# Moving part of the patch-sum pooling from the Vector engine to TensorE identity matmuls in the steps that run without expert tiles

A Trainium2 kernel in raw Bass, reviewed for correctness before it was run.

## The reference

~~~python
import numpy as np
import jax
import jax.numpy as jnp
def _softmax(x, axis=-1):
    return jax.nn.softmax(x, axis=axis)
def _gelu(x):
    return jax.nn.gelu(x, approximate=True)
def _silu(x):
    return jax.nn.silu(x)
def _sigmoid(x):
    return jax.nn.sigmoid(x)
def _layernorm(x, axis=-1, eps=1e-05):
    m = jnp.mean(x, axis=axis, keepdims=True)
    v = jnp.var(x, axis=axis, keepdims=True)
    return (x - m) / jnp.sqrt(v + eps)
def _scatter_add(tgt, idx, src, axis=0):
    return tgt.at[idx].add(src)
def _segment_sum(src, seg, n):
    return jax.ops.segment_sum(src, seg, n)
kernel_name = 'mk_vit_tower_d1_tok_img768_r4_7cfedf'
def setup_inputs(seed: int=0):
    np.random.seed(seed)
    _w = jnp.asarray
    def _rec_inputs():
        import jax
        import jax.numpy as jnp
        _rk = jax.random.key(seed)
        x = -0.000147625 + 0.999875 * jax.random.normal(jax.random.fold_in(_rk, 1), (64, 12, 224, 224), jnp.float32)
        return x
    x = _rec_inputs()
    def _L0_tok_setup():
        import jax, jax.numpy as jnp
        import numpy as np
        IMG = 224
        PATCH = 16
        EMBED = 192
        C = 12
        B = 64
        key = jax.random.key(seed)
        k1, k2 = jax.random.split(key)
        x = jax.random.normal(k1, (B, C, IMG, IMG), dtype=jnp.float32)
        channel_weights = jax.random.normal(k2, (C, EMBED), dtype=jnp.float32)
        return {'x': x, 'channel_weights': channel_weights}
    _L0_tok_all = _L0_tok_setup()
    _L0_tok_in = {k: v for k, v in _L0_tok_all.items() if k in ('channel_weights',)}
    del _L0_tok_all
    def _L0_attn_setup():
        import jax, jax.numpy as jnp
        import numpy as np
        import math
        DIM = 192
        NUM_HEADS = 12
        HEAD_DIM = DIM // NUM_HEADS
        ORDER = 2
        SCALE = HEAD_DIM ** (-0.5)
        key = jax.random.key(seed)
        ks = jax.random.split(key, 5)
        B, N, C = (8, 256, DIM)
        x = jax.random.normal(ks[0], (B, N, C), dtype=jnp.float32)
        w_qkv = jax.random.normal(ks[1], (C, 3 * C), dtype=jnp.float32) * C ** (-0.5)
        w_proj = jax.random.normal(ks[2], (C, C), dtype=jnp.float32) * C ** (-0.5)
        b_proj = jax.random.normal(ks[3], (C,), dtype=jnp.float32) * 0.02
        return {'x': x, 'w_qkv': w_qkv, 'w_proj': w_proj, 'b_proj': b_proj}
    _L0_attn_all = _L0_attn_setup()
    _L0_attn_in = {k: v for k, v in _L0_attn_all.items() if k in ('w_qkv', 'w_proj', 'b_proj')}
    del _L0_attn_all
    def _L0_ffn_setup():
        import jax, jax.numpy as jnp
        import numpy as np
        E, C, F, K = (8, 192, 768, 2)
        key = jax.random.key(seed)
        k0, k1, k2, k3 = jax.random.split(key, 4)
        B, T = (8, 512)
        return {'x': jax.random.normal(k0, (B, T, C), jnp.float32), 'router_w': jax.random.normal(k1, (E, C), jnp.float32) * 0.02, 'w1': jax.random.normal(k2, (E, C, F), jnp.float32) * 0.02, 'b1': jnp.zeros((E, F), jnp.float32), 'w2': jax.random.normal(k3, (E, F, C), jnp.float32) * 0.02, 'b2': jnp.zeros((E, C), jnp.float32)}
    _L0_ffn_all = _L0_ffn_setup()
    _L0_ffn_in = {k: v for k, v in _L0_ffn_all.items() if k in ('router_w', 'w1', 'b1', 'w2', 'b2')}
    del _L0_ffn_all
    return {'x': x, 'L0_tok_channel_weights': _L0_tok_in['channel_weights'], 'L0_attn_w_qkv': _L0_attn_in['w_qkv'], 'L0_attn_w_proj': _L0_attn_in['w_proj'], 'L0_attn_b_proj': _L0_attn_in['b_proj'], 'L0_ffn_router_w': _L0_ffn_in['router_w'], 'L0_ffn_w1': _L0_ffn_in['w1'], 'L0_ffn_b1': _L0_ffn_in['b1'], 'L0_ffn_w2': _L0_ffn_in['w2'], 'L0_ffn_b2': _L0_ffn_in['b2']}
def reference(x, L0_tok_channel_weights, L0_attn_w_qkv, L0_attn_w_proj, L0_attn_b_proj, L0_ffn_router_w, L0_ffn_w1, L0_ffn_b1, L0_ffn_w2, L0_ffn_b2):
    import jax
    import jax.numpy as jnp
    def _L0_tok_ref(x, channel_weights):
        import jax, jax.numpy as jnp
        import numpy as np
        IMG = 224
        PATCH = 16
        EMBED = 192
        C = 12
        B = 64
        Bb, Cc, H, W = x.shape
        K = PATCH
        n = H // K
        pooled = x.reshape(Bb, Cc, n, K, n, K).sum(axis=(3, 5))
        out = jnp.einsum('bcij,ce->bije', pooled, channel_weights)
        return out.reshape(Bb, n * n, EMBED)
    def _L0_attn_ref(x, w_qkv, w_proj, b_proj):
        import jax, jax.numpy as jnp
        import numpy as np
        import math
        DIM = 192
        NUM_HEADS = 12
        HEAD_DIM = DIM // NUM_HEADS
        ORDER = 2
        SCALE = HEAD_DIM ** (-0.5)
        B, N, C = x.shape
        H, Dh = (NUM_HEADS, HEAD_DIM)
        qkv = (x @ w_qkv).reshape(B, N, 3, H, Dh)
        qkv = jnp.transpose(qkv, (2, 0, 3, 1, 4))
        q, k, v = (qkv[0], qkv[1], qkv[2])
        q = q * SCALE
        qk = jnp.einsum('bhnd,bhmd->bhnm', q, k)
        attn = jnp.ones_like(qk)
        x_power = qk
        for i in range(1, ORDER + 1):
            attn = attn + x_power / math.factorial(i)
            if i < ORDER:
                x_power = x_power * qk
        attn = jax.nn.relu(attn)
        attn = attn / jnp.sum(attn, axis=-1, keepdims=True)
        out = jnp.einsum('bhnm,bhmd->bhnd', attn, v)
        out = jnp.transpose(out, (0, 2, 1, 3)).reshape(B, N, C)
        return out @ w_proj + b_proj
    def _L0_ffn_ref(x, router_w, w1, b1, w2, b2):
        import jax, jax.numpy as jnp
        import numpy as np
        E, C, F, K = (8, 192, 768, 2)
        B, T, Cc = x.shape
        flat = x.reshape(-1, Cc)
        logits = flat @ router_w.T
        probs = jax.nn.softmax(logits.astype(jnp.float32), axis=-1)
        top_w, top_i = jax.lax.top_k(probs, K)
        top_w = (top_w / top_w.sum(-1, keepdims=True)).astype(x.dtype)
        out = jnp.zeros_like(flat)
        for e in range(E):
            w_e = jnp.sum(top_w * (top_i == e), axis=-1)[:, None]
            h = jax.nn.gelu(flat @ w1[e] + b1[e], approximate=False)
            out = out + w_e * (h @ w2[e] + b2[e])
        return out.reshape(B, T, Cc)
    h = _L0_tok_ref(x, L0_tok_channel_weights)
    h = h + _L0_attn_ref(_layernorm(h, axis=-1), L0_attn_w_qkv, L0_attn_w_proj, L0_attn_b_proj)
    h = h + _L0_ffn_ref(_layernorm(h, axis=-1), L0_ffn_router_w, L0_ffn_w1, L0_ffn_b1, L0_ffn_w2, L0_ffn_b2)
    return h
_drawn_inputs = setup_inputs
def setup_inputs(seed=0):
    import zlib
    import numpy as np
    out = dict(_drawn_inputs(seed))
    spreads = {'L0_ffn_b1': (0.0, 0.8), 'L0_ffn_b2': (0.0, 2.0)}
    factors = {'L0_attn_w_qkv': 8.0,
     'L0_attn_w_proj': 8.0,
     'L0_attn_b_proj': 172.344,
     'L0_ffn_router_w': 8.0,
     'L0_ffn_w1': 8.0,
     'L0_ffn_w2': 8.0}
    for name, (base, spread) in spreads.items():
        noise = np.random.default_rng([zlib.crc32(name.encode()), seed]).standard_normal(out[name].shape)
        drawn = base * np.exp(spread * noise) if base else spread * noise
        out[name] = jnp.asarray(drawn.astype(out[name].dtype))
    for name, factor in factors.items():
        out[name] = (out[name] * factor).astype(out[name].dtype)
    return out
~~~

## The kernel before

This version passed the check below.

Parts that the change does not touch are left out, as marked.

~~~python
from contextlib import ExitStack
import numpy as np
import concourse.bass as bass
from concourse import mybir
ALU = mybir.AluOpType
ACT = mybir.ActivationFunctionType
F32 = mybir.dt.float32
F32R = mybir.dt.float32r
BF16 = mybir.dt.bfloat16
I32 = mybir.dt.int32
U32 = mybir.dt.uint32
AX = mybir.AxisListType
B, C, IMG, PATCH = 64, 12, 224, 16
G = IMG // PATCH
NTOK = G * G
E = 192
HEADS, HD = 12, 16
NE, FF = 8, 768
EPS = 1e-5
IPS = 4
STEPS = B // IPS
TOK = NTOK // 2
NT = 2 * IPS
EIGHTH = PATCH * PATCH // 8
GROUPS = IPS * C // 16
NSUM = GROUPS * NTOK
U = C + 1
NF = U * (U + 1) // 2
FOFF = [sum(U - a for a in range(i)) for i in range(U)]
HV = HD + 1
NV = HEADS * HV
ATT = E + U
KA = (ATT + 1) // 2
KB = ATT - KA
RES = E + NE
ROW = E + NE + 1
T = 512
TP = T // 128
MC = FF // 128
KH = E // 2
KB1 = E - 128
HF = FF // 2
FB = 5
TOKENS = B * NTOK
CAP = TOKENS + T
IDLE = NE * CAP
CHUNKS = 14
XSLOTS = 7
HALVES = 2
SUMS = NSUM // (CHUNKS * HALVES)
TILES_PER_STEP = 3
PRO = 4
WIDE = 4
MIDDLE = (STEPS - PRO + WIDE) * TILES_PER_STEP
SURE = (STEPS - PRO + 2) * TILES_PER_STEP
TU = TP // 2
TAIL = 3
TILES = MIDDLE + TAIL * TILES_PER_STEP
def halves_left():
    left = (2 * TOKENS - T * SURE + NE * (128 * TU - 1)) // (128 * TU)
    for _ in range(SURE, MIDDLE):
        left = max(left - 2, min(left, NE) - 1)
    return left
for _s in range(PRO, STEPS):
    assert 2 * NTOK * IPS * _s - T * (TILES_PER_STEP * (_s - PRO + 1) + 1) > NE * (T - 1)
# ... lines 66 to 68 left out
_C = {}
_W = 0
for _n, _w in (("ident", 128), ("mixinit", 2 * IPS * C), ("spread", IPS * C), ("block", IPS * C),
               ("self", 2 * NF), ("selg", 4 * NF),
               ("e00", U), ("wvinit", NV), ("iota", NE), ("base", NE), ("ids", NT),
# ... lines 74 to 76 left out
CONSTS = _W
def constants():
    c = np.zeros((128, CONSTS), np.float32)
    def put(name, a, rows):
        o, w = _C[name]
        c[:rows, o:o + w] = np.asarray(a, np.float32).reshape(rows, w)
    put("ident", np.eye(128), 128)
    w = IPS * C
    put("mixinit", np.eye(w, 2 * w), w)
    put("spread", np.tile(np.eye(C), (1, IPS)), C)
    put("block", np.kron(np.eye(IPS), np.ones((C, C))), w)
    first = np.zeros((U, NF))
    second = np.zeros((U, NF))
    once = np.ones(NF)
    for i in range(U):
        for k in range(i, U):
            f = FOFF[i] + k - i
            first[i, f] = second[k, f] = 1
            if i == k:
                once[f] = 0.5
    put("self", np.concatenate([first * once, second], 1), U)
    put("selg", np.concatenate([first * once, second, second * once, first], 1), U)
    e00 = np.zeros((U, U))
    e00[0, 0] = 1
    put("e00", e00, U)
    wv = np.zeros((U, HEADS, HV))
    wv[0, :, HD] = 1
    put("wvinit", wv, U)
    put("iota", np.tile(np.arange(NE), (128, 1)), 128)
    put("base", np.tile(np.arange(NE) * CAP, (128, 1)), 128)
    t = np.arange(NT)
    put("ids", (t % IPS) * NTOK + (t // IPS) * TOK + np.arange(TOK)[:, None], TOK)
    put("tri", np.arange(TOK)[:, None] < np.where(np.arange(128) < TOK, np.arange(128), 0), TOK)
    pad = np.arange(TOKENS, TOKENS + T, dtype=np.int32).reshape(128, TP)
    return c, pad
STEP_ALONE = """S3 P P P P P P P P P P P P P P P P S4 S5 P P S6.0 S6.1 P S6.2 P S6.3 S7.0 P P S7.1 P P S8.0 P S8.1 P S8.2 P P S8.3
    T1 S10 T2 R V.0 V.1 S11 V.2 V.3 S9 Q0 Q1 Q2 Q3""".split()
ORDER = [
    """S1 M2 S2 P P L J P N0 N1 N2 X0 M3 W0 X1 S3 N3 P Z0 P P S4 B P M4 M5 W1 P P Z1 P P P Y N4 S5 N5""".split(),
    """M0 M1 M2 X0 S6.0 P S6.1 N0 N1 S6.2 P <I M3 X1 N2 P N3 W0 P S6.3 S7.0 <F H3 <A S7.1 Z0 P P S8.0 L B M4 M5 J S8.1 P P
       W1 P Z1 P""".split(),
    """M0 S8.2 S8.3 S10 R <F <A P <N4 <N5 <Y M1 M2 <I W0 V.0 S11 N0 P X0 Z0 M3 V.1 N1 V.2 N2 P X1 S9 V.3 W1 M4 Q0 Q1 Q2
       I P L B Q3 Z1 P P M5""".split(),
    """M0 <Y <N3 <N4 <N5 <J M1 H6 <F <A""".split(),
]
LAST = """S3 P P P P P P P P P P S4 S5 P P P G0 S6.0 S6.1 S6.2 S6.3 S7.0 P S7.1 P G4 P P S8.0 S8.1 S8.2 S8.3 S10
    R V.0 V.1 V.2 P V.3 P P P S11 P G2 G1 S9 Q0 P Q1 Q2 Q3 P G3 P P P P""".split()
TAIL_ORDER = [
    """N0 M2 X0 W0 Z0 M3 X1 L B J N1 M4 M5 W1 Z1""".split(),
    """M0 M1 <N2 <Y M2 <N3 <N4 <N5 <I N0 N1 X0 M3 L B X1 N2 J M4 I W0 Z0 W1 Z1 M5 <F <A N3 N4 N5""".split(),
    """M0 <Y <F <A M1 M2 X0 W0 Z0 N0 M3 X1 N1 M4 M5 N2 L B J F A N3 N4 I W1 Z1 N5 Y""".split(),
    """M0 M1""".split(),
]
PARTS = CHUNKS * HALVES
LOW_BY_DVE = (0, 1, 2)
assert STEP_ALONE.count("P") == sum(o.count("P") for o in ORDER) == LAST.count("P") == PARTS
def vit_layer(nc, x, cw, w_qkv, w_proj, b_proj, router, w1, b1, w2, b2, consts, padids, out):
    rows_d = nc.dram_tensor("rows_d", [IDLE + T, ROW], F32, kind="Internal").ap()
    b2_d = nc.dram_tensor("b2_d", [NE, 3, E], BF16, kind="Internal").ap()
    with ExitStack() as ctx:
        def sb(name, shape, dt=F32):
            return ctx.enter_context(nc.sbuf_tensor(name, shape, dt))
        def sem(name):
            return ctx.enter_context(nc.semaphore(name))
        ps = ctx.enter_context(nc.psum_tensor("ps", [128, 8, 512], F32))
        cst = sb("cst", [128, CONSTS])
        tri = sb("tri", [TOK, 128], BF16)
        ones = sb("ones", [128, 128], BF16)
        mix = cst[0:IPS * C, _C["mixinit"][0]:_C["mixinit"][0] + 2 * IPS * C]
        small = sb("small", [C, 4])
        smallr = sb("smallr", [NE, 4])
        resA = sb("resA", [KA, RES])
        resB = sb("resB", [KB, RES])
        score = sb("score", [NF, HEADS, NF])
        b2s = sb("b2s", [NE, 3, E], BF16)
        pad = sb("pad", [128, TP, ROW])
        padi = sb("padi", [128, TP], I32)
        xbuf = sb("xbuf", [128, XSLOTS, HALVES, SUMS, EIGHTH])
        red = sb("red", [128, NSUM])
        mixg = sb("mixg", [128, GROUPS, 2 * IPS * C])
        prod = sb("prod", [TOK, NT, C])
        var1 = sb("var1", [TOK, NT])
        rstd1 = sb("rstd1", [TOK, NT])
        newton = sb("newton", [TOK, 2, NT])
        phi = sb("phi", [TOK, NT, NF])
        gts = sb("gts", [U, IPS, NF])
        phiT = sb("phiT", [NF, NT * TOK])
        gws = sb("gws", [NF, IPS, NV])
# ... lines 165 to 213 left out
        def part_of(t):
            flat = t.rearrange("p a b -> p (a b)") if len(t.shape) == 3 else t.rearrange("p a b c -> p (a b c)")
            used = [0]
            def view(rows, *dims):
# ... lines 218 to 220 left out
                names = " ".join("abc"[:len(dims)])
                return v.rearrange(f"p ({names}) -> p {names}", **{k: d for k, d in zip("abc", dims)})
            return view
        in_hid, in_xr = part_of(hid[:]), part_of(xr[:])
        repeat = in_hid(IPS * C, IPS * C * 8)
# ... lines 226 to 232 left out
        gram, cwT, rtT = in_xr(C, C + IPS * C), in_xr(KH, 2, U), in_xr(KH, 2, NE)
        pos = prod[:].rearrange("p t c -> p (t c)")[:, 0:NT * NE]
        bmat = ys[0:U].rearrange("p a n e -> p (a n e)")[:, 0:HEADS * 2 * NF].rearrange("p (h f) -> p h f", h=HEADS)
        wqkv = w1r[0:KH].rearrange("p b q a f -> p (b q a f)")[:, 0:2 * 3 * E].rearrange("p (a f) -> p a f", a=2)
        def const(name, rows=128):
            o, w = _C[name]
            return cst[0:rows, o:o + w]
        d_cst, d_cw, d_w, d_b2, d_pad = sem("d_cst"), sem("d_cw"), sem("d_w"), sem("d_b2"), sem("d_pad")
        d_x = [sem(f"d_x{i}") for i in range(XSLOTS)]
        d_h1, d_scat, d_add = sem("d_h1"), sem("d_scat"), sem("d_add")
        d_rows = [sem(f"d_rows{i}") for i in range(3)]
        d_w1 = [sem(f"d_w1_{i}") for i in range(3)]
        d_late = [sem(f"d_late{i}") for i in range(3)]
        d_w2 = sem("d_w2")
        SETUP = {
            "pool": ["zeros", "fills", "pad"],
            "dve": ["copies", "cwc", "router", "cwT", "rtT", "gram", "wide", "mix", "mixg", "b2", "amat"]
                   + [f"score{h}" for h in range(HEADS)] + ["score"],
            "act": ["resT", "logits", "values", "qk", "bmat"] + [f"factors{h}" for h in range(HEADS)],
            "pe": ["turned", "gram", "wide", "blocks", "mixg", "turned_res", "logits", "values", "qk", "amat", "bmat"]
                  + [f"factors{h}" for h in range(HEADS)],
        }
        s_set = {e: sem(f"set_{e}") for e in SETUP}
        def given(engine, name, ins):
            ins.then_inc(s_set[engine], 1)
        def set_wait(eng, engine, name):
            eng.wait_ge(s_set[engine], SETUP[engine].index(name) + 1)
        s_dve = sem("dve_step")
        s_dvs = sem("dve_setup")
        s_dvp = sem("dve_pick")
        s_dvg = sem("dve_gate")
        s_pooled = sem("pooled")
        s_mix = sem("mix_ready")
        s_phi = sem("phi_ready")
        s_g, s_phT = sem("moments_ready"), sem("phiT_turned")
        s_gts, s_phTs = sem("moments_copied"), sem("phiT_copied")
        s_gw, s_gws = sem("gw_ready"), sem("gw_copied")
        s_u, s_us = sem("u_ready"), sem("u_copied")
        s_num, s_att = sem("num_ready"), sem("att_ready")
        s_turn, s_tA, s_tB = sem("att_turned"), sem("attT_by_act"), sem("attT_by_dve")
        s_res, s_h1 = sem("residual_ready"), sem("residual_copied")
        s_gap, s_th, s_norm = sem("gap_ready"), sem("tanh_ready"), sem("rows_normalised")
        s_mask, s_rank = sem("mask_ready"), sem("rank_ready")
        s_slots = sem("slots_ready")
        s_pick = sem("tile_picked")
        s_free = sem("adds_landed")
        s_idx = sem("row_numbers_kept")
        s_xt, s_xa, s_xd = sem("rows_turned"), sem("xT_by_act"), sem("xT_by_dve")
        s_w1h, s_w1l = sem("w1_high_ready"), sem("w1_low_ready")
        s_h, s_hT = sem("hidden_ready"), sem("hidden_gelu")
        s_n, s_y, s_ys = sem("chunk_added"), sem("y_ready"), sem("y_scaled")
        s_gate = sem("gate_ready")
        s_avail = sem("lists_counted")
        s_waits = sem("waits_passed")
        s_ends = sem("list_ends_ready")
        NUMB, TURN, RESB = (1, 2, 0, 1), (2, 0, 1, 2), (0, 1, 2, 0)
        USES = ("M0", "M1", "M2", "X0", "M3", "X1", "M4", "M5")
        def bank(b, name):
            return 3 + (len(USES) * b + USES.index(name)) % 3
        in_tail = [False]
        at_end = [False]
        rank_bank, lone = [2], [False]
        def groups(j):
            if isinstance(j, int):
                return TP if j < MIDDLE else TU
            return TU if in_tail[0] else TP
        def ybank(g, b, n):
            return 6 + n // 2 if g == TP else (0, 6, 7)[b % 3]
        def yout(g, b, n):
            return ps[:, ybank(g, b, n), (n % 2) * E:(n % 2 + 1) * E]
        def adds_before(j):
            if groups(j) == TP:
                return j * (16 * TP) + 16 * TP
            return (j - MIDDLE) * (16 * TU) + 16 * TP * (MIDDLE + 1)
        def factors(h):
            return ps[0:NF, 3 + h % FB, 0:4 * NF].rearrange("p (a b f) -> p b a f", a=2, b=2)
        now = [0, -1]
        def loads_to(ahead, each):
            return (now[0] + (now[1] + ahead) // TILES_PER_STEP) * each + each
        wv3 = const("wvinit", U).rearrange("p (h v) -> p h v", h=HEADS)
        outv = out[0:TOKENS].rearrange("(b h p) e -> b p h e", h=2, p=TOK)
        def tiles_do(eng, handlers, s=None, i=None, with_tiles=True, with_step=True, pooling=True, last=False):
            part = 0
            lone[0] = not with_tiles and not last
            rank_bank[0] = 6 if lone[0] else 2
            lists = [LAST if last else STEP_ALONE]
            if with_tiles:
                lists = TAIL_ORDER if at_end[0] else ORDER
            for b, names in enumerate(lists):
                for name in names:
                    before = name[0] == "<"
                    if name[before] in "LBJHFMWZXNYAI":
                        if with_tiles and name[before] in handlers:
                            now[:] = [i, b - before]
                            handlers[name[before]](i * TILES_PER_STEP + b - before, (b - before) % 3,
                                                   *([int(name[before + 1:])] if name[before + 1:] else []))
                    elif name[0] == "P":
                        if with_step and pooling and "P" in handlers:
                            handlers["P"](s, part)
                        part += 1
                    elif with_step:
                        stage, quarter = (name.split(".") + [""])[0:2] if name[0] != "Q" else ("Q", name[1:])
                        if stage in handlers:
                            handlers[stage](s, *([int(quarter)] if quarter else []))
        def schedule(eng, handlers, before_tail=None):
            tiles_do(eng, handlers, s=0, with_tiles=False)
            with eng.Fori(1, PRO - 1) as s:
                tiles_do(eng, handlers, s=s, with_tiles=False)
            tiles_do(eng, handlers, s=PRO - 1, with_tiles=False, last=True)
            with eng.Fori(PRO, STEPS - 1) as s:
                tiles_do(eng, handlers, s=s, i=s - PRO)
            s = STEPS - 1
            tiles_do(eng, handlers, s=s, i=s - PRO, pooling=False)
            if before_tail:
                before_tail()
            at_end[0] = True
            for i in range(WIDE):
                tiles_do(eng, handlers, i=i + MIDDLE // TILES_PER_STEP - WIDE, with_step=False)
# ... lines 351 to 353 left out
            in_tail[0] = at_end[0] = False
        def after_first(s):
            return not isinstance(s, int) or s > 0
        def later(stage):
            return lambda s, *a: stage(s, *a) if after_first(s) else None
        def wait_first(eng, signal, value):
            eng.wait_ge(signal, value)
            eng.sem_inc(s_waits, 1)
        block = ctx.enter_context(nc.Block())
        @block.sync
        def _(sp):
            sp.dma_start(cst[:], consts).then_inc(d_cst, 16)
            def load_chunk(s, k):
                sp.dma_start(xbuf[:, k % XSLOTS].rearrange("p h n w -> p (h n w)"),
                             x[bass.ds(s * (CHUNKS * 128) + k * 128, 128)]).then_inc(d_x[k % XSLOTS], 16)
            weights = [
                (wqkv, w_qkv.rearrange("(h p) f -> p h f", p=KH)),
# ... lines 371 to 379 left out
            for dst, src in weights:
                sp.dma_start(dst, src).then_inc(d_w, 16)
            for k in range(2, XSLOTS):
                load_chunk(0, k)
            for k in range(CHUNKS):
                sp.wait_ge(s_pooled, HALVES * (k + 1))
                load_chunk((k + XSLOTS) // CHUNKS, (k + XSLOTS) % CHUNKS)
            set_wait(sp, "pool", "pad")
            sp.dma_start(rows_d[IDLE:IDLE + T].rearrange("(p n) c -> p n c", n=TP), pad[:]).then_inc(d_pad, 16)
# ... lines 389 to 394 left out
            def P(s, p):
                k = p // HALVES + XSLOTS
                if p % HALVES == HALVES - 1 and (k < CHUNKS or steps_left[0]):
                    sp.wait_ge(s_pooled, s * PARTS + PARTS + p + 1)
                    load_chunk(s + 1 + k // CHUNKS, k % CHUNKS)
            def load_rows(j, buf, listed, first=False):
                wait_first(sp, s_pick, j + 1)
                row = sp.value_load(seli[0:1, buf, 1:2], min_val=0, max_val=IDLE)
                if not first:
                    wait_first(sp, s_xt, j * 2 - 2)
                    wait_first(sp, s_idx, j - 1)
# ... lines 406 to 410 left out
            def load_w1(j, buf, first=False):
                wait_first(sp, s_pick, j + 1)
                e = sp.value_load(seli[0:1, buf, 0:1], min_val=0, max_val=NE - 1)
                if not first:
                    wait_first(sp, s_w1l, 2 * j - 3)
                    wait_first(sp, s_hT, j * MC - 2 * MC + 2)
# ... lines 417 to 428 left out
            def J(j, b):
                load_w1(j + 2, (b + 2) % 3)
            def S10(s):
                if isinstance(s, int) and s < PRO - 1:
                    for e in range(s * NE // (PRO - 1), (s + 1) * NE // (PRO - 1)):
                        sp.dma_start(w2a[:, e].rearrange("p m f -> p (m f)"), w2[e]).then_inc(d_w2, 16)
                sp.wait_ge(s_h1, s * IPS + IPS)
                for hf in range(2):
                    sp.dma_start(outv[bass.ds(s * IPS, IPS), :, hf].rearrange("b p e -> p b e"),
                                 h1s[:, hf * IPS:(hf + 1) * IPS, 0:E]).then_inc(d_h1, 16)
            def G4(s):
                for j in range(2):
                    load_rows(j, j, PRO - 1, first=True)
# ... lines 442 to 473 left out
        def _(pool):
# ... lines 475 to 500 left out
            def A(j, b):
# ... lines 502 to 504 left out
                for n in range(g):
                    pool.indirect_dma_start(
                        out, bass.IndirectOffsetOnAxis(ap=ridx[:, b, n:n + 1], axis=0),
                        ys[:, b, n, :], None, compute_op=ALU.add).then_inc(d_add, 16)
            def H(j, b, m):
                if not at_end[0]:
                    wait_first(pool, s_h, j * MC + m + 1)
            def Z(j, b, q):
# ... lines 513 to 519 left out
                nc.gpsimd.tensor_tensor(w1l[:, :, cols], w1r[:, nb, q], w1h[:, :, cols].bitcast(F32),
                                        ALU.subtract).then_inc(s_w1l, 1)
            def G0(s):
                wait_first(pool, d_pad, 32)
                for n in range(TP):
                    pool.indirect_dma_start(
                        out, bass.IndirectOffsetOnAxis(ap=padi[:, n:n + 1], axis=0),
                        pad[:, n, 0:E], None, compute_op=ALU.add).then_inc(d_add, 16)
            def G1(s):
                Z(-1, -1, 0)
# ... lines 530 to 532 left out
        def _(act):
# ... lines 534 to 546 left out
            given("act", "qk", copy(qk[:].rearrange("p a h u -> p (a h u)"), ps[0:HD, 5, 0:2 * HEADS * U]))
            def S3(s):
                act.wait_ge(s_g, s + 1)
                copy(gts[:].rearrange("p i f -> p (i f)"), ps[0:U, 0, 0:IPS * NF]).then_inc(s_gts, 1)
                act.wait_ge(s_phT, s + 1)
                copy(phiT[:].rearrange("p (a b) -> p a b", a=2), ps[0:NF, 1:3, 0:IPS * TOK]).then_inc(s_phTs, 1)
            def S4(s):
                act.wait_ge(s_gw, s + 1)
                copy(gws[:].rearrange("p (a b) v -> p a (b v)", a=2), ps[0:NF, 0:2, 0:2 * NV]).then_inc(s_gws, 1)
            def S5(s):
                act.wait_ge(s_u, s + 1)
                hh = HEADS // 2
                w = hh * IPS * HV
                copy(us[:, 0:hh].rearrange("p h i v -> p (h i v)"), ps[0:NF, 2, 0:w])
                copy(us[:, hh:HEADS].rearrange("p h i v -> p (h i v)"), ps[0:NF, 0, 0:w]).then_inc(s_us, 1)
            def S7(s, g):
                act.wait_ge(s_turn, s * 4 + 2 * g + 1)
                copy(attA[:, g * IPS * TOK:(g + 1) * IPS * TOK],
                     ps[0:KA, TURN[2 * g], 0:IPS * TOK]).then_inc(s_tA, 1)
            def S8(s, q):
                if q == 0:
                    if after_first(s):
# ... lines 569 to 645 left out
        def _(pe):
# ... lines 647 to 700 left out
            given("pe", "amat", last)
            def S1(s):
                pe.wait_ge(s_pooled, s * PARTS + PARTS)
                for hf in range(2):
                    for g in range(GROUPS):
# ... lines 706 to 708 left out
                last.then_inc(s_mix, 1)
            def S3(s):
                pe.wait_ge(s_phi, s + 1)
                for i in range(IPS):
# ... lines 713 to 719 left out
                last.then_inc(s_phT, 1)
            def S4(s):
                pe.wait_ge(s_gts, s + 1)
                pe.wait_ge(s_phTs, s + 1)
# ... lines 724 to 726 left out
                last.then_inc(s_gw, 1)
            def S5(s):
                pe.wait_ge(s_gws, s + 1)
                for h in range(HEADS):
                    w = IPS * HV
                    bank, o = (2, h) if h < HEADS // 2 else (0, h - HEADS // 2)
                    last = mm(ps[0:NF, bank, o * w:(o + 1) * w].rearrange("p (i v) -> p i v", i=IPS),
                              score[:, h, :], gws[:, :, h * HV:(h + 1) * HV], start=True, stop=True)
                last.then_inc(s_u, 1)
            def S6(s, q):
                if q == 0:
                    pe.wait_ge(s_us, s + 1)
                elif q == 3:
                    pe.wait_ge(s_att, s * 4 + 1)
                for t in (2 * q, 2 * q + 1):
                    last = mm(ps[0:TOK, NUMB[q], (t % 2) * NV:(t % 2 + 1) * NV],
                              phiT[:, t * TOK:(t + 1) * TOK], us[:, :, t % IPS, :], start=True, stop=True)
                    if t % 2:
                        last.then_inc(s_num, 1)
            def S7(s, g):
                for c in range(2):
                    k, w, o = 2 * g + c, (KA, KB)[c], (0, KA)[c]
# ... lines 749 to 753 left out
                    last.then_inc(s_turn, 1)
            def S8(s, q):
                pe.wait_ge(s_tA, s * 2 + (1, 2, 2, 2)[q])
                pe.wait_ge(s_tB, s * 2 + (1, 1, 2, 2)[q])
                if q == 3:
                    pe.wait_ge(s_h1, s * 4 + 1)
                for t in (2 * q, 2 * q + 1):
                    o = ps[0:TOK, RESB[q], (t % 2) * RES:(t % 2 + 1) * RES]
                    mm(o, attA[:, t * TOK:(t + 1) * TOK], resA[:], start=True, stop=False)
                    last = mm(o, attB[:, t * TOK:(t + 1) * TOK], resB[:], start=False, stop=True)
                last.then_inc(s_res, 1)
            def S9(s):
                pe.wait_ge(s_mask, s + 1)
                w = (NT + 1) * NE
                mm(ps[:, rank_bank[0], 0:w], tri[:], mask[:], start=True, stop=False)
                for k in range(1, NT + 1):
                    last = mm(ps[:, rank_bank[0], k * NE:w], ones[0:TOK], mask[:, 0:w - k * NE], start=False, stop=k == NT)
                last.then_inc(s_rank, 1)
            def M(j, b, m):
# ... lines 773 to 785 left out
                for i, (w, r) in enumerate(parts):
                    last = mm(ps[:, bank(b, f"M{m}"), 0:128 * g], w, r, start=i == 0, stop=i == len(parts) - 1)
                last.then_inc(s_h, 1)
            def X(j, b, q, first=False):
                nb = (b + 1) % 3
                if q == 0:
                    pe.wait_ge(d_rows[nb], loads_to(1, 16))
                if not first:
                    pe.wait_ge(s_hT, j * MC + (3, 5)[q])
                for n in range(groups(j + 1)):
# ... lines 796 to 798 left out
            def N(j, b, m):
# ... lines 800 to 806 left out
                for n in range(g):
                    cols = slice(n * 128, (n + 1) * 128)
                    if m == 0 and n % 2 == 0:
                        pe.wait_ge(s_ys, j * TP + (n + 2 if g == TP else 0))
                        mm(ps[:, ybank(g, b, n), 0:2 * E].rearrange("p (a e) -> p a e", a=2), ones[:],
                           b2t[:, b, :].unsqueeze(1).to_broadcast([128, 2, E]), start=True, stop=False)
                    last = mm(yout(g, b, n), hid[:, m % 3, cols], w, start=False,
                              stop=m == MC - 1 and n % 2 == 1)
                    if m == MC - 1 and n == 1 and g == TP:
                        last.then_inc(s_y, 1)
                last.then_inc(s_n, 1)
            def G2(s):
                now[:] = [0, -1]
                X(-1, -1, 0, first=True)
                X(-1, -1, 1, first=True)
            def G3(s):
                pe.wait_ge(d_w2, 16 * NE)
                now[:] = [0, 0]
                M(0, 0, 0)
                M(0, 0, 1)
            set_wait(pe, "dve", "amat")
            for h in range(HEADS):
                last = mm(ps[0:U, h // 2, (h % 2) * 2 * NF:(h % 2 + 1) * 2 * NF], amat[:, h, :],
                          const("self", U), start=True, stop=True)
            given("pe", "bmat", last)
            set_wait(pe, "act", "bmat")
            set_wait(pe, "dve", "mixg")
            S1(0)
            selg = const("selg", U)
            for h in range(HEADS):
                if h >= FB:
                    set_wait(pe, "dve", f"score{h - FB}")
                for k in range(4):
                    last = mm(ps[0:NF, 3 + h % FB, k * NF:(k + 1) * NF], selg[:, k * NF:(k + 1) * NF],
                              bmat[:, h, (k % 2) * NF:(k % 2 + 1) * NF], start=True, stop=True)
                given("pe", f"factors{h}", last)
                if h == 4:
                    S3(0)
                elif h == 9:
                    S4(0)
            set_wait(pe, "dve", "score")
            def T1(s):
                pe.wait_ge(s_h1, s * 4 + 2)
                S1(s + 1)
            schedule(pe, {"S1": S1, "T1": T1, "S3": later(S3), "S4": later(S4), "S5": S5, "S6": S6, "S7": S7, "S8": S8,
                          "S9": S9, "M": M, "X": X, "N": N, "G2": G2, "G3": G3})
        @block.vector
        def _(dve):
            V = nc.vector
            links = {"step": 44, "pick": 9, "gate": 1}
            own_sem = {"step": s_dve, "pick": s_dvp, "gate": s_dvg}
            pos_ = {k: 0 for k in links}
            def mark(ins, kind="step"):
                pos_[kind] += 1
                return ins.then_inc(own_sem[kind], 1)
            def own(i, kind="step", alone=False):
                wait = wait_first if alone else type(dve).wait_ge
                wait(dve, own_sem[kind], i * links[kind] + pos_[kind])
            def bc(ap, n):
                return ap.unsqueeze(len(ap.shape)).to_broadcast(list(ap.shape) + [n])
            def P(s, p, first=False):
                k, h = p // HALVES, p % HALVES
                if p == 0 and not first:
                    dve.wait_ge(s_mix, s + 1)
                if h == 0:
                    dve.wait_ge(d_x[k % XSLOTS], (s + 1) * (16 * CHUNKS // XSLOTS) + 16 * (k // XSLOTS) + 16)
                V.tensor_reduce(red[:, p * SUMS:(p + 1) * SUMS], xbuf[:, k % XSLOTS, h], AX.X,
                                ALU.add).then_inc(s_pooled, 1)
            n_set = [0]
            n_early = [0]
            def link(ins):
                n_set[0] += 1
                ins.then_inc(s_dvs, 1)
                dve.wait_ge(s_dvs, n_set[0])
            pooled = iter(range(PARTS))
            def pool_first(n):
                for _ in range(n):
                    P(-1, next(pooled), first=True)
            dve.wait_ge(d_cst, 16)
            V.tensor_copy(repeat.rearrange("p (k u) -> p k u", u=8),
                          const("ident", IPS * C)[:, 0:IPS * C].unsqueeze(2).to_broadcast([IPS * C, IPS * C, 8]))
            V.tensor_copy(base[:], const("base"))
            V.tensor_copy(cons[:], const("base"))
            V.tensor_copy(ids[:], const("ids", TOK))
            given("dve", "copies", V.tensor_copy(tri[:], const("tri", TOK)))
            dve.wait_ge(d_cw, 32)
            link(V.tensor_reduce(small[:, 0:1], cws[:], AX.X, ALU.add))
            link(V.tensor_scalar(small[:, 1:2], small[:, 0:1], -1.0 / E, None, ALU.mult))
            given("dve", "cwc", V.tensor_scalar(cwc[:], cws[:], small[:, 1:2], None, ALU.add))
            link(V.tensor_reduce(smallr[:, 0:1], rts[:], AX.X, ALU.add))
            link(V.tensor_scalar(smallr[:, 1:2], smallr[:, 0:1], -1.0 / E, None, ALU.mult))
            given("dve", "router", V.tensor_scalar(rts[:], rts[:], smallr[:, 1:2], None, ALU.add))
            pool_first(1)
            set_wait(dve, "pe", "turned")
            given("dve", "cwT", V.tensor_copy(cwT[:, :, 1:U], ps[0:KH, 0, 0:2 * C].rearrange("p (a c) -> p a c", a=2)))
            given("dve", "rtT", V.tensor_copy(rtT[:], ps[0:KH, 0, 64:64 + 2 * NE].rearrange("p (a c) -> p a c", a=2)))
            pool_first(1)
            set_wait(dve, "pe", "gram")
# ... lines 905 to 921 left out
            def inverse_root(s, y, v):
                mark(V.tensor_scalar(y.bitcast(I32), v.bitcast(I32), -0.5, float(0x5f3759df), ALU.mult, ALU.add))
                own(s)
                for _ in range(3):
# ... lines 926 to 930 left out
                    mark(V.scalar_tensor_tensor(out=y, in0=newton[:, 1], scalar=1.5, in1=y,
                                                op0=ALU.add, op1=ALU.mult))
                    own(s)
            att_ch = att[:, :, E:E + C]
            def S2(s, round=None):
# ... lines 936 to 944 left out
                own(round)
                mark(V.tensor_reduce(var1[:], prod[:], AX.X, ALU.add))
                own(round)
                mark(V.tensor_scalar(var1[:], var1[:], EPS, None, ALU.add))
                own(round)
                inverse_root(round, rstd1[:], var1[:])
# ... lines 951 to 956 left out
            ahead = []
            def T2(s):
                before = pos_["step"]
                S2(s + 1, s)
                ahead.append(pos_["step"] - before)
            def S6(s, q):
                dve.wait_ge(s_num, s * 4 + q + 1)
                num = ps[0:TOK, NUMB[q], 0:2 * NV].rearrange("p (a h v) -> p a h v", a=2, h=HEADS)
# ... lines 965 to 968 left out
                V.tensor_tensor(att[:, 2 * q:2 * q + 2, 0:E].rearrange("p a (h d) -> p a h d", h=HEADS),
                                num[:, :, :, 0:HD], bc(rden[:], HD), ALU.mult).then_inc(s_att, 1)
            def S7(s, g):
                dve.wait_ge(s_turn, s * 4 + 2 * g + 2)
                V.tensor_copy(attB[:, g * IPS * TOK:(g + 1) * IPS * TOK],
                              ps[0:KB, TURN[2 * g + 1], 0:IPS * TOK]).then_inc(s_tB, 1)
            def S8(s, q):
                dve.wait_ge(s_h1, s * 4 + q + 1)
                for t in (2 * q, 2 * q + 1):
                    V.bn_stats(stats[:, t, :], h1s[:, t, 0:E])
                    last = V.max(top[:, t, :], h1s[:, t, E:RES])
                mark(last)
            def S10(s):
                own(s, alone=True)
                for t in range(NT):
# ... lines 984 to 994 left out
                V.tensor_tensor(mask[:, 0:NT * NE].rearrange("p (t e) -> p t e", t=NT), hot[:, 0:NT, :],
                                hot[:, NT:2 * NT, :], ALU.add).then_inc(s_mask, 1)
            def R(s):
                inverse_root(s, rstd2[:], var2[:])
                V.scalar_tensor_tensor(out=shift2[:].unsqueeze(2), in0=mv[:, :, 0:1], scalar=-1.0,
                                       in1=rstd2[:].unsqueeze(2), op0=ALU.mult, op1=ALU.mult)
                V.tensor_tensor(gap[:], gap[:], rstd2[:], ALU.mult).then_inc(s_gap, 1)
            def S11(s):
                if after_first(s):
                    dve.wait_ge(d_scat, s * (32 * NT))
# ... lines 1005 to 1013 left out
                mark(V.tensor_tensor(rows[:, :, E:E + NE], hotw[:, 0:NT, :], hotw[:, NT:2 * NT, :], ALU.add))
            def S9(s):
                dve.wait_ge(s_rank, s + 1)
                own(s)
# ... lines 1018 to 1026 left out
                own(s)
                V.tensor_reduce(sloti[:], hotw[:], AX.X, ALU.max).then_inc(s_slots, 1)
                if ahead:
                    assert pos_["step"] == links["step"] + ahead.pop(), pos_
# ... lines 1031 to 1036 left out
            primed = []
            def S1(s):
                pos_["step"] = 0
                if primed:
# ... lines 1041 to 1063 left out
            def X(j, b, q, first=False):
                nb = (b + 1) % 3
                g = groups(j + 1)
                if q == 0:
# ... lines 1068 to 1076 left out
                    own(j + 1, "gate")
                    V.tensor_reduce(gate[:, nb, 0:g], gmul[:, 0:g], AX.X, ALU.add).then_inc(s_gate, 1)
                else:
                    dve.wait_ge(s_xa, j * 2 + 4)
# ... lines 1081 to 1092 left out
            def I(j, b):
# ... lines 1094 to 1096 left out
                V.tensor_reduce(ridx[:, nb, 0:g], xr[:, nb, 0:g, ROW - 1:ROW].bitcast(I32), AX.X,
                                ALU.max).then_inc(s_idx, 1)
            def G0(s):
                count_rows(1)
                L(-2, -2)
# ... lines 1102 to 1138 left out
_INS = ["x", "L0_tok_channel_weights", "L0_attn_w_qkv", "L0_attn_w_proj", "L0_attn_b_proj", "L0_ffn_router_w",
        "L0_ffn_w1", "L0_ffn_b1", "L0_ffn_w2", "L0_ffn_b2"]
def kernel(**inputs):
# ... lines 1142 to 1145 left out
    def give(name, a):
        arrays[name] = np.ascontiguousarray(a)
        args.append(nc.dram_tensor(name, arrays[name].shape, mybir.dt.from_np(arrays[name].dtype),
# ... lines 1149 to 1164 left out
    args.append(nc.dram_tensor("result", (TOKENS + T, E), F32, kind="ExternalOutput").ap())
# ... lines 1166 to 1169 left out
~~~

## The change

In the opening steps, where no expert tiles run, TensorE has spare time while the Vector engine is busy pooling. For the first seven of the 28 parts of such a step, TensorE multiplies the identity by four 8-wide slices of the x chunk and accumulates them in PSUM, so 32 addends per sum become 8. The Vector engine then reduces the shorter rows from PSUM into `red`. The new semaphore `s_fold` reports each folded part, and `s_pooled` returns each PSUM region for the next step.

~~~diff
--- before.py
+++ after.py
@@ -108,27 +108,29 @@
     put("ids", (t % IPS) * NTOK + (t // IPS) * TOK + np.arange(TOK)[:, None], TOK)
     put("tri", np.arange(TOK)[:, None] < np.where(np.arange(128) < TOK, np.arange(128), 0), TOK)
     pad = np.arange(TOKENS, TOKENS + T, dtype=np.int32).reshape(128, TP)
     return c, pad
-STEP_ALONE = """S3 P P P P P P P P P P P P P P P P S4 S5 P P S6.0 S6.1 P S6.2 P S6.3 S7.0 P P S7.1 P P S8.0 P S8.1 P S8.2 P P S8.3
-    T1 S10 T2 R V.0 V.1 S11 V.2 V.3 S9 Q0 Q1 Q2 Q3""".split()
+STEP_ALONE = """K.0 K.1 K.2 K.3 K.4 S3 K.5 K.6 P P P P P P P P P P P P P P P S4 S5 P S6.0 P S6.1 P S6.2 P S6.3 P S7.0 P P S7.1 P P
+    S8.0 P S8.1 P S8.2 P P S8.3 T1 S10 T2 R V.0 V.1 S11 V.2 V.3 S9 Q0 Q1 Q2 Q3""".split()
 ORDER = [
     """S1 M2 S2 P P L J P N0 N1 N2 X0 M3 W0 X1 S3 N3 P Z0 P P S4 B P M4 M5 W1 P P Z1 P P P Y N4 S5 N5""".split(),
     """M0 M1 M2 X0 S6.0 P S6.1 N0 N1 S6.2 P <I M3 X1 N2 P N3 W0 P S6.3 S7.0 <F H3 <A S7.1 Z0 P P S8.0 L B M4 M5 J S8.1 P P
        W1 P Z1 P""".split(),
     """M0 S8.2 S8.3 S10 R <F <A P <N4 <N5 <Y M1 M2 <I W0 V.0 S11 N0 P X0 Z0 M3 V.1 N1 V.2 N2 P X1 S9 V.3 W1 M4 Q0 Q1 Q2
        I P L B Q3 Z1 P P M5""".split(),
     """M0 <Y <N3 <N4 <N5 <J M1 H6 <F <A""".split(),
 ]
-LAST = """S3 P P P P P P P P P P S4 S5 P P P G0 S6.0 S6.1 S6.2 S6.3 S7.0 P S7.1 P G4 P P S8.0 S8.1 S8.2 S8.3 S10
+LAST = """K.0 K.1 K.2 K.3 K.4 S3 K.5 K.6 P P P P P P P P P P S4 S5 P P P G0 S6.0 S6.1 S6.2 S6.3 S7.0 P S7.1 P G4 P P S8.0 S8.1 S8.2 S8.3 S10
     R V.0 V.1 V.2 P V.3 P P P S11 P G2 G1 S9 Q0 P Q1 Q2 Q3 P G3 P P P P""".split()
 TAIL_ORDER = [
     """N0 M2 X0 W0 Z0 M3 X1 L B J N1 M4 M5 W1 Z1""".split(),
     """M0 M1 <N2 <Y M2 <N3 <N4 <N5 <I N0 N1 X0 M3 L B X1 N2 J M4 I W0 Z0 W1 Z1 M5 <F <A N3 N4 N5""".split(),
     """M0 <Y <F <A M1 M2 X0 W0 Z0 N0 M3 X1 N1 M4 M5 N2 L B J F A N3 N4 I W1 Z1 N5 Y""".split(),
     """M0 M1""".split(),
 ]
 PARTS = CHUNKS * HALVES
+FOLDED = 7
+FOLD = EIGHTH // 4
 LOW_BY_DVE = (0, 1, 2)
 assert STEP_ALONE.count("P") == sum(o.count("P") for o in ORDER) == LAST.count("P") == PARTS
 def vit_layer(nc, x, cw, w_qkv, w_proj, b_proj, router, w1, b1, w2, b2, consts, padids, out):
     rows_d = nc.dram_tensor("rows_d", [IDLE + T, ROW], F32, kind="Internal").ap()
@@ -262,8 +264,9 @@
         s_dvp = sem("dve_pick")
         s_dvg = sem("dve_gate")
         s_pooled = sem("pooled")
         s_mix = sem("mix_ready")
+        s_fold = sem("pieces_folded")
         s_phi = sem("phi_ready")
         s_g, s_phT = sem("moments_ready"), sem("phiT_turned")
         s_gts, s_phTs = sem("moments_copied"), sem("phiT_copied")
         s_gw, s_gws = sem("gw_ready"), sem("gw_copied")
@@ -290,9 +293,9 @@
         def bank(b, name):
             return 3 + (len(USES) * b + USES.index(name)) % 3
         in_tail = [False]
         at_end = [False]
-        rank_bank, lone = [2], [False]
+        rank_bank, lone, by_pe = [2], [False], [False]
         def groups(j):
             if isinstance(j, int):
                 return TP if j < MIDDLE else TU
             return TU if in_tail[0] else TP
@@ -305,16 +308,19 @@
                 return j * (16 * TP) + 16 * TP
             return (j - MIDDLE) * (16 * TU) + 16 * TP * (MIDDLE + 1)
         def factors(h):
             return ps[0:NF, 3 + h % FB, 0:4 * NF].rearrange("p (a b f) -> p b a f", a=2, b=2)
+        def folded(p):
+            return ps[:, 3 + p // 3, p % 3 * SUMS * FOLD:(p % 3 + 1) * SUMS * FOLD].rearrange("q (n w) -> q n w", w=FOLD)
         now = [0, -1]
         def loads_to(ahead, each):
             return (now[0] + (now[1] + ahead) // TILES_PER_STEP) * each + each
         wv3 = const("wvinit", U).rearrange("p (h v) -> p h v", h=HEADS)
         outv = out[0:TOKENS].rearrange("(b h p) e -> b p h e", h=2, p=TOK)
         def tiles_do(eng, handlers, s=None, i=None, with_tiles=True, with_step=True, pooling=True, last=False):
             part = 0
             lone[0] = not with_tiles and not last
+            by_pe[0] = not with_tiles
             rank_bank[0] = 6 if lone[0] else 2
             lists = [LAST if last else STEP_ALONE]
             if with_tiles:
                 lists = TAIL_ORDER if at_end[0] else ORDER
@@ -844,12 +850,21 @@
                     S3(0)
                 elif h == 9:
                     S4(0)
             set_wait(pe, "dve", "score")
+            pe.sem_inc(s_fold, FOLDED)
+            def K(s, p):
+                k, h = p // HALVES, p % HALVES
+                pe.wait_ge(d_x[k % XSLOTS], (s + 1) * (16 * CHUNKS // XSLOTS) + 16 * (k // XSLOTS) + 16)
+                pe.wait_ge(s_pooled, s * PARTS + p + 1)
+                for w in range(0, EIGHTH, FOLD):
+                    last = mm(folded(p), ident, xbuf[:, k % XSLOTS, h, :, w:w + FOLD], start=w == 0,
+                              stop=w == EIGHTH - FOLD)
+                last.then_inc(s_fold, 1)
             def T1(s):
                 pe.wait_ge(s_h1, s * 4 + 2)
                 S1(s + 1)
-            schedule(pe, {"S1": S1, "T1": T1, "S3": later(S3), "S4": later(S4), "S5": S5, "S6": S6, "S7": S7, "S8": S8,
+            schedule(pe, {"S1": S1, "T1": T1, "K": later(K), "S3": later(S3), "S4": later(S4), "S5": S5, "S6": S6, "S7": S7, "S8": S8,
                           "S9": S9, "M": M, "X": X, "N": N, "G2": G2, "G3": G3})
         @block.vector
         def _(dve):
             V = nc.vector
@@ -867,9 +882,13 @@
             def P(s, p, first=False):
                 k, h = p // HALVES, p % HALVES
                 if p == 0 and not first:
                     dve.wait_ge(s_mix, s + 1)
-                if h == 0:
+                if by_pe[0] and after_first(s) and p < FOLDED:
+                    dve.wait_ge(s_fold, s * FOLDED + p + 1)
+                    V.tensor_reduce(red[:, p * SUMS:(p + 1) * SUMS], folded(p), AX.X, ALU.add).then_inc(s_pooled, 1)
+                    return
+                if h == 0 or p == FOLDED:
                     dve.wait_ge(d_x[k % XSLOTS], (s + 1) * (16 * CHUNKS // XSLOTS) + 16 * (k // XSLOTS) + 16)
                 V.tensor_reduce(red[:, p * SUMS:(p + 1) * SUMS], xbuf[:, k % XSLOTS, h], AX.X,
                                 ALU.add).then_inc(s_pooled, 1)
             n_set = [0]
~~~

## The check

The check is the build for the chip, then a run in the instruction-level simulator with its race detector on. The run must end, and the outputs must be finite and agree with the reference within bounds. The ways it can end:

A. it passes
B. a data race: two accesses to the same memory (SBUF, PSUM or DRAM) that nothing orders, a PSUM bank conflict among them
C. a semaphore race: a wait that different increments can meet, or an increment or clear that is not ordered with a wait and can change what the wait sees
D. deadlock or hang: instructions wait on each other for ever, whether the build finds the cycle, the simulator stops, or the run times out
E. NaN or inf turns up in an output or on the way
F. wrong values: finite, but they differ from the reference by more than the check allows
G. a read of memory that was never written or still holds another tile's data, or an access out of bounds
H. the build refuses the kernel: no space, an operand or instruction that the hardware rules do not allow, or a check of the builder such as low-precision accumulation
I. the chip stops the program with an error

## The review, before the run

**PSUM banks 3 to 5 (highest risk).** `folded(p)` places part p in bank `3 + p // 3`, at column `p % 3 * SUMS * FOLD`. With SUMS = 21 and FOLD = 8, a part takes 168 fp32 columns. Parts 0–2 therefore share bank 3 (504 of 512 columns), parts 3–5 share bank 4, and part 6 has bank 5. TensorE writes them and the Vector engine reads them.

Two waits order the two engines:
- The reader waits with `dve.wait_ge(s_fold, s * FOLDED + p + 1)`, which means K(s,p) is done.
- The writer waits with `pe.wait_ge(s_pooled, s * PARTS + p + 1)`. Setup pooling adds 28, so this value means P(s-1,p) is done.

Per region this is exact. Per bank it is not.

Take s = 1. P(1,0) may start at s_fold = 8, right after K(1,0). K(1,1) needs only s_pooled ≥ 30, which is P(0,1) from the previous step. Nothing orders P(1,0), reading bank 3 columns 0–167, with K(1,1) and K(1,2), writing bank 3 columns 168–503 on the same partitions. The same holds for P(1,1) with K(1,2), and for P(1,3) and P(1,4) with later writes to bank 4.

The Trainium skill's PSUM page says a TensorE write and a VectorE read on one bank and quadrant collide even at disjoint columns.

Timing cannot be relied on to hide it. PE issues K.0 to K.4 back to back right after the previous step's S9. DVE can still have T2, R, S11 and its own S9 chain before P(s,0). If DVE catches up, each P starts when its K completes, which is when the next K begins writing the same bank.

The rest of the kernel respects banks. S6 and S8 signal after both tiles of a bank. N waits `n + 2` on `s_ys` before it reopens a two-tile bank. `factors` takes one bank per head.

**Other users of banks 3–5.** Setup's `factors` reads end before `set_wait(pe, "dve", "score")`. S9 uses bank 6 in lone steps. In LAST, G2 and G3 write banks 3 and 4 after PE's S6.3 has waited on `s_att`, which DVE raises after P(s,0..6). Safe.

**xbuf.** PE waits on `d_x` with the same value DVE uses. The refill waits for `s_pooled`, which follows `s_fold`, which follows the last matmul reading the part. Chunk 3 is split between PE (part 6) and DVE (part 7); the refill waits for part 7, and `p == FOLDED` restores DVE's `d_x` wait. Safe.

**red.** The `s_mix` wait at p = 0 stays ahead of the new branch, so S1's reads are still protected.

**s_fold counts.** `pe.sem_inc(s_fold, FOLDED)` stands for the skipped step 0. Steps 1, 2 and 3 add 7 each, giving 28. DVE's waits run from 8 to 28. `later(K)` and `after_first(s)` agree, and `by_pe` is true for STEP_ALONE and LAST only.

**Deadlock.** K(s,p) needs only chunks loaded after step s-1's pooling. K.5 and K.6 follow PE's S3, whose `s_phi` should come from T2 in the previous step. No cycle seen.

**Schedule.** STEP_ALONE holds 15 + 13 = 28 P entries, so the assert passes. "K" is not one of the tile letters, so it reaches the step branch.

**Shapes and accumulation.** Output and moving operand are both [128, 21, 8]. Start is at w = 0 and stop at w = 24. Groups in one bank run one after another, so clearing the written bits does not lose a partial sum; finished data stays.

**Numerics.** An fp32 identity product only changes the order of summation. The definitions of `ident` and `mm` are hidden, leaving a small build risk.

**Least trust:** three separately signalled parts in one bank through `folded(p)`.

A 0.17, B 0.68, C 0.03, D 0.02, E 0.01, F 0.03, G 0.01, H 0.04, I 0.01

Forecast: B.

## The result

The version failed with a data race.

~~~text
PsumBankConflict: PSUM bank conflict (core 0): DVE READ(ps) and the earlier PE WRITE(ps) both use PSUM bank 3, partitions 0-31, and nothing orders them: the earlier instruction is PE instruction #246 and engine DVE is only synchronized with PE instructions through #238. Two engines may not access one 2048-byte PSUM bank within the same 32-partition quadrant at the same time, reads included and whether or not their bytes overlap (here partitions 0-127 on PE and 0-127 on DVE): the bank is one single-ported RAM per partition and the hardware does not arbitrate. On trn2 the NEFF runs to completion and NRT reports TRAINIUM_NC_ERROR_TYPE_PSUM_COLLISION (NRT_EXEC_COMPLETED_WITH_ERR, code 1004), a colliding read can return corrupted data and a colliding Activation or DVE write is mostly dropped; measured for every pairing of a PE write, an Activation read or write and a DVE read or write in one block, clean across quadrants and across banks. Order the two with a semaphore wait, or put them on different banks. (neuron-cc's scheduler fences such pairs, in a pass concourse does not run; Tile serializes the accesses to each PSUM bank.)
Prior Instruction I-4473 :  PE Matmult out=[dt.float32@ps_set+1872:[[4096, 128], [1, 168]]] in=[dt.float32@xbuf_set+1368:[[9408, 128], [32, 21], [1, 8]], dt.float32@cst_set:[[1235, 128], [1, 128]]] start_tensor_calc=False stop_tensor_calc=True tile_size=(128, 128) tile_position=(0, 0)  update:S[pieces_folded]++1
Current Instruction I-8351 : DVE TensorReduce wait:S[pieces_folded]>=R[DVE_tmp_8348] out=[dt.float32@red_set:[[588, 128], [1, 21]]] in=[dt.float32@ps_set+1536:[[4096, 128], [8, 21], [1, 8]]] op=AluOpType.add axis=AxisListType.X  update:S[pooled]++1
~~~

## The repair

A later version passed the same check. Against the failing version:

~~~diff
--- before.py
+++ after.py
@@ -849,19 +849,19 @@
                 if h == 4:
                     S3(0)
                 elif h == 9:
                     S4(0)
             set_wait(pe, "dve", "score")
             pe.sem_inc(s_fold, FOLDED)
             def K(s, p):
                 k, h = p // HALVES, p % HALVES
                 pe.wait_ge(d_x[k % XSLOTS], (s + 1) * (16 * CHUNKS // XSLOTS) + 16 * (k // XSLOTS) + 16)
-                pe.wait_ge(s_pooled, s * PARTS + p + 1)
+                pe.wait_ge(s_pooled, s * PARTS + FOLDED)
                 for w in range(0, EIGHTH, FOLD):
                     last = mm(folded(p), ident, xbuf[:, k % XSLOTS, h, :, w:w + FOLD], start=w == 0,
                               stop=w == EIGHTH - FOLD)
                 last.then_inc(s_fold, 1)
             def T1(s):
                 pe.wait_ge(s_h1, s * 4 + 2)
                 S1(s + 1)
             schedule(pe, {"S1": S1, "T1": T1, "K": later(K), "S3": later(S3), "S4": later(S4), "S5": S5, "S6": S6, "S7": S7, "S8": S8,
                           "S9": S9, "M": M, "X": X, "N": N, "G2": G2, "G3": G3})
@@ -878,19 +878,19 @@
                 wait = wait_first if alone else type(dve).wait_ge
                 wait(dve, own_sem[kind], i * links[kind] + pos_[kind])
             def bc(ap, n):
                 return ap.unsqueeze(len(ap.shape)).to_broadcast(list(ap.shape) + [n])
             def P(s, p, first=False):
                 k, h = p // HALVES, p % HALVES
                 if p == 0 and not first:
                     dve.wait_ge(s_mix, s + 1)
                 if by_pe[0] and after_first(s) and p < FOLDED:
-                    dve.wait_ge(s_fold, s * FOLDED + p + 1)
+                    dve.wait_ge(s_fold, s * FOLDED + min(p // 3 * 3 + 3, FOLDED))
                     V.tensor_reduce(red[:, p * SUMS:(p + 1) * SUMS], folded(p), AX.X, ALU.add).then_inc(s_pooled, 1)
                     return
                 if h == 0 or p == FOLDED:
                     dve.wait_ge(d_x[k % XSLOTS], (s + 1) * (16 * CHUNKS // XSLOTS) + 16 * (k // XSLOTS) + 16)
                 V.tensor_reduce(red[:, p * SUMS:(p + 1) * SUMS], xbuf[:, k % XSLOTS, h], AX.X,
                                 ALU.add).then_inc(s_pooled, 1)
             n_set = [0]
             n_early = [0]
             def link(ins):
~~~

## Which parts matter

Each of these was run through the same check:

- only the part of the repair at lines 858 to 858 (from `pe.wait_ge(s_pooled, s * PARTS + p + 1)`) of the failing version: failed with a data race, as before
- only the part of the repair at lines 887 to 887 (from `dve.wait_ge(s_fold, s * FOLDED + p + 1)`) of the failing version: passed the check

## Why

The fault is a bank shared by three separately signalled parts. `folded(p)` puts part p in bank `3 + p // 3`, at column `p % 3 * SUMS * FOLD`. With SUMS = 21 and FOLD = 8, that is 168 columns per part. Parts 0, 1 and 2 share bank 3, parts 3, 4 and 5 share bank 4, and part 6 is alone in bank 5.

The Vector engine's wait is `dve.wait_ge(s_fold, s * FOLDED + p + 1)`. For p = 0 it is met when K(s,0) has finished. TensorE has then only begun bank 3, because K.1 and K.2 follow K.0 directly in the list and nothing makes them wait for P(s,0).

The tool's offsets name the two parts:
- The read at `ps_set+1536` is 3 × 512 + 0, so it is part 0 of bank 3. Its output `red_set` at offset 0 agrees.
- The write at `ps_set+1872` is 3 × 512 + 336, and 336 = 2 × 168, so it is part 2 of bank 3. Its input `xbuf_set+1368` is 2 × 672 + 24, the last of the four slices, and `stop_tensor_calc=True` agrees.

Each part takes four matmuls. The gap from #238 to #246 is eight, which is two parts. So the Vector engine had synchronised with the end of part 0 and knew nothing of parts 1 and 2. Columns 0–167 and 336–503 do not overlap, but the rule is per bank and quadrant.

The wait value in the message is a register, which fits the loop over steps 1 and 2. The message does not say which of the two trips it was.

The cure is the Vector-engine line, `dve.wait_ge(s_fold, s * FOLDED + min(p // 3 * 3 + 3, FOLDED))`. Parts 0–2 now wait for a step count of 3, parts 3–5 for 6 and part 6 for 7. A folded part is read only after the step's last fold into its bank. This line alone passed the check. It is a real order between the engines, and it does not merely quiet the checker. Reads of bank 3 may still run beside writes to bank 4, which is allowed.

The other line, `pe.wait_ge(s_pooled, s * PARTS + FOLDED)`, failed alone with the same kind of race. It guards the opposite direction: this step's writes against the previous step's reads.

On paper the old value `s * PARTS + p + 1` looks too small there as well, since for K(s,0) it names only P(s-1,0) while, from s = 2 on, P(s-1,1) and P(s-1,2) read the same bank. The code closes that gap elsewhere. T1 of step s-1 calls `S1(s + 1)`, which for K's step s means `pe.wait_ge(s_pooled, s * PARTS + PARTS)`. TensorE passes that wait before any K(s,p), so all 28 parts of the previous step are already reduced. Both the old and the new value in K are already met. The changed line states the bank rule locally but adds no order in this schedule.

The evidence does not show how often the two accesses would overlap in time, nor what the longer wait costs in speed.

## On a chip

It could do harm on a chip: the Trainium skill's PSUM page reports that a TensorE write and a VectorE read in one bank and quadrant raise `PSUM_COLLISION` (status 1004) when they overlap in time, disjoint columns included, and that colliding reads mostly return wrong data. Wrong pooled sums could then reach `red`. Nothing in the code holds the two apart, but no run shown establishes whether they would meet in time on hardware.

## The review in hindsight

The review was right and named the very pair of parts: "Nothing orders P(1,0), reading bank 3 columns 0–167, with K(1,1) and K(1,2), writing bank 3 columns 168–503". The deciding step was turning `folded(p)` into banks and columns, then asking about order per bank after finding it exact per region ("Per region this is exact. Per bank it is not.").

One small flaw remains. It took `pe.wait_ge(s_pooled, s * PARTS + p + 1)` as the writer's effective limit ("K(1,1) needs only s_pooled ≥ 30"). TensorE had already waited for 56 in T1's `S1(s + 1)` of step 0. That did not change the forecast. It would have shown that only the Vector engine's wait needed to change, which the runs of the parts confirm.

Its timing argument was not needed either: the message objects that nothing orders the pair and measures no overlap.

## What to carry to other kernels

When several pieces are packed into one PSUM bank and handed from TensorE to a reader, signal or wait per bank: the reader of the first piece must wait for every write into that bank that is not itself made to wait for the read. Disjoint columns do not make it safe, because the collision rule is per bank and 32-partition quadrant. Check both directions, writer against earlier readers and reader against later writers, and include waits the engine has already passed, since one of them may already cover a direction.
